# A change to a kernel

A Trainium2 kernel in raw Bass. Each change is traced through the code before it is run; then its result is given, and at the end why.

## The inputs

From the reference program:

~~~python
kernel_name = 'mk_vit_tower_d1_tok_img512_r4_0ab9c4'
~~~

The reference program's inputs, by name, type and shape:

~~~text
x: float32 [128, 3, 224, 224]
L0_tok_W: float32 [128, 2352]
L0_tok_b: float32 [128]
L0_tok_class_token: float32 [1, 128]
L0_tok_pos_embed: float32 [65, 128]
L0_attn_W_c: float32 [256, 128]
L0_ffn_ln_in_g: float32 [128]
L0_ffn_ln_in_b: float32 [128]
L0_ffn_router_w: float32 [128, 16]
L0_ffn_router_b: float32 [16]
L0_ffn_ew1: float32 [16, 128, 512]
L0_ffn_eb1: float32 [16, 512]
L0_ffn_ew2: float32 [16, 512, 128]
L0_ffn_eb2: float32 [16, 128]
L0_ffn_sw1: float32 [128, 256]
L0_ffn_sb1: float32 [256]
L0_ffn_sw2: float32 [256, 128]
L0_ffn_sb2: float32 [128]
L0_ffn_ff_ln_g: float32 [128]
L0_ffn_ff_ln_b: float32 [128]
L0_ffn_ff_w1: float32 [128, 512]
L0_ffn_ff_b1: float32 [512]
L0_ffn_ff_w2: float32 [512, 128]
L0_ffn_ff_b2: float32 [128]
~~~

## The kernel

This version passes the check below. Parts that the changes do not touch are left out, as marked.

~~~python
from contextlib import ExitStack
import numpy as np
import concourse.bass as bass
from concourse import mybir
F32 = mybir.dt.float32
F32R = mybir.dt.float32r
BF16 = mybir.dt.bfloat16
U32 = mybir.dt.uint32
I32 = mybir.dt.int32
ALU = mybir.AluOpType
ACT = mybir.ActivationFunctionType
AX = mybir.AxisListType
P = 128
D = 128
BATCH, CH, IMG, PATCH = 128, 3, 224, 28
NP = IMG // PATCH
SEQ = NP * NP
KROWS = CH * PATCH
PATCH_TILES = BATCH * SEQ // P
TILES = PATCH_TILES + 1
GT = 4
GTOK = GT * P
GIMG = GTOK // SEQ
GROUPS = PATCH_TILES // GT
TOKENS = TILES * P
E, DH, DS = 16, 512, 256
EC, SC = DH // P, DS // P
TOPK = 2
TEMP = 0.7
SHARED = 0.25
EPS = 1e-5
EROWS = 256
EH = EROWS // P
CAP = -(-TOKENS // EROWS) * EROWS + EROWS
EXPERT_TILES = (TOKENS * TOPK + E * (EROWS - 1)) // EROWS
SPARE_TILES = EXPERT_TILES - TOKENS * TOPK // EROWS
ZROWS = E * CAP + SPARE_TILES * EROWS
MAIN = 21
BLOCKS = ((0, 32), (32, 64), (64, KROWS))
EXTRA = PATCH - MAIN
W_TILES = -(-MAIN // 4)
FOURTH = 96
DVE_GAPS = [(0, 0), (0, 2), (0, 4), (1, 4), (1, 6), (1, 0), (1, 2)]
POOL_GAPS = [(0, 1), (0, 3), (0, 5), (0, 6), (0, 7), (1, 3), (1, 5), (1, 7), (1, 1)]
assert MAIN == len(BLOCKS) * EXTRA and MAIN % 4 == 1
QUADS = MAIN // 4
UNITS = QUADS + 1
HALVES = 2
HTOK, HIMG = GTOK // HALVES, GIMG // HALVES
N_LOADS = 18
EARLY = 7
SH_ORDER = list(range(GROUPS + 1))
C_ID, C_MASK, C_CLS, C_KEEP, C_IOTA, C_PREF, C_BASE, C_TILE = 0, 128, 192, 193, 194, 210, 338, 354
C_TOK, C_NONE = C_TILE + 1, C_TILE + 1 + TILES
C_CAP = C_NONE + 2
C_END = C_CAP + 2 * EH
ZW = D + 2
# ... lines 58 to 62 left out
V_LG, V_LB, V_FG, V_FB, V_TB = V_FB2 + 1, V_FB2 + 2, V_FB2 + 3, V_FB2 + 4, V_FB2 + 5
V_END = V_TB + 1
# ... lines 65 to 81 left out
def build(nc, consts, x, tok_w, tok_b, cls_tok, pos, w_c, ln_g, ln_b, r_w, r_b, ew1, eb1, ew2, eb2,
          sw1, sb1, sw2, sb2, f_g, f_b, fw1, fb1, fw2, fb2, out):
    with ExitStack() as ctx:
        def sb(name, shape, dt=F32):
            return ctx.enter_context(nc.sbuf_tensor(name, shape, dt))
        def sem(name):
            return ctx.enter_context(nc.semaphore(name))
        def dram(name, shape, dt=F32):
            return nc.dram_tensor(name, shape, dt, kind="Internal").ap()
# ... lines 91 to 115 left out
        XCOLS = GIMG * NP * IMG
        XZ = XCOLS // 4
# ... lines 118 to 122 left out
        carved = [0]
        def carve(n):
            carved[0] += n
            assert carved[0] <= 2 * XCOLS
            return region[:, carved[0] - n:carved[0]]
        W = EC * P
# ... lines 129 to 139 left out
        yout = [carve(EH * D).rearrange("p (h d) -> p h d", h=EH) for _ in range(2)]
        fw1_t = carve(DH)
        fw2_t = carve(EC * D).rearrange("p (c d) -> p c d", c=EC)
        r_res = carve(TILES * D)
        sh_res = carve(TILES * D)
        carved[0] = shared_with_stage3
        moe = carve(GT * D).rearrange("p (t d) -> p t d", t=GT)
        z4 = carve(GT * D).rearrange("p (t d) -> p t d", t=GT)
        h4T = carve(GTOK)
        ffs = carve(EC * GTOK).rearrange("p (c r) -> p c r", c=EC)
        assert carved[0] <= eh_at
        carved[0] = eh_at
        gat = [carve(GT * TOPK * D).rearrange("p (t k d) -> p t k d", t=GT, k=TOPK) for _ in range(2)]
# ... lines 153 to 166 left out
        def tm(name):
            return sb(name, [P, GT, D])
# ... lines 169 to 183 left out
        st = sb("st", [P, GT, 6])
        mv = sb("mv", [P, GT, 2])
        var1 = sb("var1", [P, GT])
        rstd1 = sb("rstd1", [P, GT])
        var2 = sb("var2", [P, 2 * GT])
        rstd2 = sb("rstd2", [P, 2 * GT])
        rs1 = sb("rs1", [P, GT])
        rs2 = sb("rs2", [P, GT])
        mx = sb("mx", [P, GT])
        sm = sb("sm", [P, GT])
        rsm = sb("rsm", [P, GT])
        st2 = sb("st2", [P, GT, 6])
        mv2 = sb("mv2", [P, GT, 2])
        gsm = sb("gsm", [P, GT])
# ... lines 198 to 204 left out
        m2 = sb("m2", [P, GT, E], BF16)
# ... lines 206 to 212 left out
        nt = sb("nt", [P, E])
# ... lines 214 to 225 left out
        bank = [ctx.enter_context(nc.psum_tensor(f"bank{i}", [P, 512], F32)) for i in range(8)]
        def tiles_of(b, w=D):
            return bank[b][:, 0:GT * w].rearrange("p (t d) -> p t d", t=GT)
# ... lines 229 to 231 left out
        SHU_BANK, SHD_BANK = (1, 6), (0, 2)
# ... lines 233 to 271 left out
        shu_done, shu_used, shr_ready = sem("shu_done"), sem("shu_used"), sem("shr_ready")
        gat_loaded = [sem(f"gat_loaded{u}") for u in range(2)]
        fw_parts, h4l_ready, mix0_done = sem("fw_parts"), sem("h4l_ready"), sem("mix0_done")
        hth_ready, htl_ready = sem("hth_ready"), sem("htl_ready")
        u_done, u_used = sem("u_done"), sem("u_used")
        shd_done, mix_done = sem("shd_done"), sem("mix_done")
        var4_ready, rstd4_ready, z4_ready, tz_done, h4T_ready = (
            sem("var4_ready"), sem("rstd4_ready"), sem("z4_ready"), sem("tz_done"), sem("h4T_ready"))
        ffd_done, res_ready, out_ready, out_stored = (
            sem("ffd_done"), sem("res_ready"), sem("out_ready"), sem("out_stored"))
        wait_carried = sem("wait_carried")
        dve_step3 = sem("dve_step3")
        A_STEPS, R_STEPS = 7, 16
        FF_BANK = (0, 1, 2, 3)
        FFD_BANK = (4, 7)
        DVE_STEPS, DVE_STEPS3 = A_STEPS + R_STEPS, 2
        def bc(ap, shape):
            return ap.to_broadcast(shape)
        def groups(eng, first, last, body):
            assert (last - first) % 2 == 0
            with eng.Fori(0, (last - first) // 2) as i:
                for j in range(first, first + 2):
                    body(i * 2 + j, j % 2, i + j // 2)
        def one(body, g):
            body(g, g % 2, g // 2)
        def plain(eng):
            eng.sem_inc(wait_carried, 1)
        def sh_tiles(i):
            return GT if SH_ORDER[i] < GROUPS else 1
        def col(n):
            return cols[:, n:n + 1]
        def half(k, u):
            return xb[k].rearrange("p (u t x) -> p u t x", u=HALVES, x=PATCH)[:, u]
        def block_parts(k, u, n):
            lo, hi = BLOCKS[n]
            buf = half(k, u)
            hi = lo + P - FOURTH
            return buf[FOURTH:P, :, n * EXTRA:(n + 1) * EXTRA], buf[lo:hi, :, MAIN:PATCH]
        def zero_gap(eng, g, b, done):
            w = XCOLS // GIMG
            eng.memset(xb[g][2 * 32:FOURTH, b * w:(b + 1) * w], 0.0).then_inc(done, 1)
        def units_before(g, u):
            return g * (HALVES * UNITS) + u * UNITS
        def zero_tails(eng, first):
            eng.wait_ge(tail_ready, 1)
            with eng.Fori(0, E // 8) as e:
                rows = [eng.value_load(tail[0:1, bass.ds(e * 4 + (first + n), 1)], min_val=0, max_val=ZROWS - EROWS)
                        for n in range(4)]
                for row in rows:
                    eng.dma_start(z_rows[bass.ds(row, EROWS)].rearrange("(p h) d -> p h d", p=P), zsrc)\
                       .then_inc(tails_zeroed, 16)
        block = ctx.enter_context(nc.Block())
        @block.sync
        def _(sp):
            def load_x(g, k, u):
                for b in range(u * HIMG, (u + 1) * HIMG):
                    if isinstance(g, int) and g < 2:
                        for eng_zeroed, order in ((gap_zeroed_dve, DVE_GAPS), (gap_zeroed_pool, POOL_GAPS)):
                            if (g, b) in order:
                                sp.wait_ge(eng_zeroed, order.index((g, b)) + 1)
                    dst = xb[k][0:KROWS].rearrange("p (b n w) -> p b n w", b=GIMG, n=NP)[:, b]
                    for c in range(CH):
                        src = x[bass.ds(g * GIMG + b, 1), c].rearrange("o (n y) w -> y (o n) w", y=PATCH)
                        sp.dma_start(dst[c:KROWS:CH], src).then_inc(x_loaded[k][u], 16)
            def reload_x(g, k, u):
                sp.wait_ge(xact_ready, units_before(g - 2, u + 1))
                load_x(g, k, u)
            def stores(r, k, h, nt=GT):
                tile = r * GT - GT if nt == GT else PATCH_TILES
                sp.wait_ge(hT_ready, r + 1)
                sp.dma_start(ht_dram[:, bass.ds(tile, nt)],
                             hT[:, 0:nt * P].rearrange("p (t c) -> p t c", t=nt)).then_inc(hT_free, 16)
                sp.wait_ge(r_ready, r + 1)
                sp.dma_start(r_dram[:, bass.ds(tile, nt)], rr[:, 0:nt]).then_inc(r_free, 16)
# ... lines 346 to 355 left out
            def step(g, k, h, nt=GT):
                reload_x(g + 2, k, 0)
                stores(g - 1, 1 - k, h - 1 + k, nt)
                reload_x(g + 2, k, 1)
# ... lines 360 to 364 left out
            def load_ht(i):
                q, nt = SH_ORDER[i], sh_tiles(i)
                sp.wait_ge(hT_free, 16 * (q + 2) if nt == GT else 16)
                if i >= 2:
                    sp.wait_ge(htl_ready, i - 1)
                sp.dma_start(ht3[i % 2][:, 0:nt * P].rearrange("p (t c) -> p t c", t=nt),
                             ht_dram[:, q * GT:q * GT + nt]).then_inc(ht_loaded[i % 2], 16)
# ... lines 372 to 387 left out
            def expert_weights(j, n):
                ex = sp.value_load(ejc[0:1, bass.ds(j, 1)], min_val=0, max_val=E - 1)
                sp.wait_ge(w1l_ready, j - 3) if n >= 4 else None
                sp.dma_start(w1b[n % 4], ew1[bass.ds(ex, 1)].rearrange("o d h -> d (o h)")).then_inc(w1_loaded[n % 4], 16)
                sp.wait_ge(down_done, j - 3) if n >= 4 else None
                sp.dma_start(w2b[n % 4], ew2[bass.ds(ex, 1)].rearrange("o (c p) d -> p (o c) d", p=P))\
                  .then_inc(w2_loaded[n % 4], 16)
            def first_row(j):
                return sp.value_load(rowj[0:1, bass.ds(j, 1)], min_val=0, max_val=ZROWS - EROWS)
            def expert_rows(j, n, row=None):
                row = first_row(j) if row is None else row
                sp.wait_ge(dstf_ready, j - 3) if n >= 4 else None
                sp.dma_start(zin[n % 4], z_rows[bass.ds(row, EROWS)].rearrange("(p h) d -> p h d", p=P))\
                  .then_inc(zin_loaded[n % 4], 16)
            def expert_loads(j, n):
                expert_rows(j, n)
                expert_weights(j, n)
# ... lines 405 to 433 left out
            def store_out(q, nt=GT):
                sp.wait_ge(out_ready, q + 2)
                res = r_res.rearrange("p (t d) -> p t d", d=D)
                for t in range(nt):
                    if nt == GT:
                        dst = out[bass.ds(q * GIMG + 2 * t, 2), 1:SEQ + 1]
                    else:
                        dst = out[:, 0]
                    sp.dma_start(dst, res[:, bass.ds(q * GT + t, 1)].rearrange("p o d -> p (o d)"))\
                      .then_inc(out_stored, 16)
            def load_gat(q, k, nt=GT):
                if not (isinstance(q, int) and q < 2):
                    sp.wait_ge(mix_done, q - 1)
                src = y_tok[0:TOPK * TOKENS].rearrange("(p t k) d -> p t (k d)", p=P, k=TOPK)
                sp.dma_start(gat[k][:, 0:nt].rearrange("p t k d -> p t (k d)"), src[:, bass.ds(q * GT, nt)])\
                  .then_inc(gat_loaded[k], 16)
            def step3(q, k, h):
                load_gat(q + 4, k)
                store_out(q)
# ... lines 453 to 469 left out
        def _(act):
# ... lines 471 to 513 left out
            def take_patch(g):
                act.wait_ge(xunit_used, units_before(g, HALVES))
                act.activation(hF[:, :], pa[:, :], ACT.Identity, bias=col(V_TB)).then_inc(hF_ready, 1)
            def take_x(g):
                act.wait_ge(t2_done, g + 1)
                act.activation(xT, t2[:, :], ACT.Copy)
                act.activation(xs[:, :, 0:SEQ - 1], t2[:, :].rearrange("p (i s) -> p i s", s=SEQ)[:, :, 0:SEQ - 1],
                               ACT.Copy).then_inc(xT_ready, 1)
            def take_z(g, k, h, nt=GT):
                if not (isinstance(g, int) and g == 0):
                    act.wait_ge(hT_free, g * 16)
                act.wait_ge(t5_done, g + 1)
                act.activation(hT[:, 0:nt * P], t5[:, 0:nt * P], ACT.Identity, scale=col(V_LG), bias=col(V_LB))\
                   .then_inc(hT_ready, 1)
            def take_r(g, k, h, nt=GT):
                if not (isinstance(g, int) and g == 0):
                    act.wait_ge(r_free, g * 16)
                act.wait_ge(rs_ready, g + 1)
                for t in range(nt):
                    ins = act.activation(rr[:, t], h2[:, t], ACT.Identity, scale=rs1[:, t:t + 1], bias=rs2[:, t:t + 1])
                ins.then_inc(r_ready, 1)
            def take_s(g):
                act.wait_ge(smax_ready, g + 1)
                act.activation(s_t[:, :, :], s_t[:, :, :], ACT.Exp).then_inc(e_ready, 1)
            def route_b(g, nt=GT):
                act.wait_ge(gate_ready, g + 1)
                act.activation(d18[:, 0:nt], d18[:, 0:nt], ACT.Exp, scale=1.0 / TEMP).then_inc(gexp_ready, 1)
            def take_a(g):
                act.wait_ge(t3_done, g + 1)
                act.activation(aT[:, :], t3[:, :], ACT.Copy).then_inc(aT_ready, 1)
            def take_c(g):
                act.wait_ge(c_done, g + 1)
                act.activation(cT[:, :], c_ps[:, :], ACT.Copy).then_inc(cT_ready, 1)
            def take_w(g, nt=GT):
                act.wait_ge(w_done, g + 1)
                act.activation(th[:, 0:nt * P], w_ps[:, 0:nt * P], ACT.Tanh, scale=0.5).then_inc(th_ready, 1)
            def ht_high(i):
                w = sh_tiles(i) * P
                act.wait_ge(ht_loaded[i % 2], i // 2 * 16 + 16)
                if i >= 2:
                    act.wait_ge(shu_done, SC * (i - 1))
                act.activation(hth[i % 2][:, 0:w], ht3[i % 2][:, 0:w], ACT.Copy).then_inc(hth_ready, 1)
            def sh_silu(i):
                w = sh_tiles(i) * P
                for c in range(SC):
                    act.wait_ge(shu_done, SC * i + c + 1)
                    if i >= 2:
                        act.wait_ge(shd_done, i - 1)
                    act.activation(shs[i % 2][:, c, 0:w], bank[SHU_BANK[c]][:, 0:w], ACT.Silu, bias=col(V_SB1 + c))\
                       .then_inc(shu_used, 1)
            def shared(i):
                sh_silu(i)
                ht_high(i + 2)
            def exp_table():
                act.activation(spare[:, :], neghalf[:, 0:1], ACT.Exp)
            def body(g, k, h, ahead=2, nt=GT, fill=False):
                def high(lo, hi):
                    if ahead:
                        copy_units(g + 1, 1 - k, lo, hi)
                def high_next(lo, hi):
                    if ahead > 1:
                        copy_units(g + 2, k, lo, hi)
# ... lines 576 to 624 left out
            def take_in(j, n):
                act.wait_ge(h2l_ready, j - 1) if n > 1 else None
                act.wait_ge(tin_done, j + 1)
                act.activation(h2T[n % 2], bank[0][:, 0:EROWS], ACT.Identity, scale=col(V_LG), bias=col(V_LB))\
                   .then_inc(h2T_ready, 1)
            def silus(j, n, ahead=True):
                ex = act.value_load(ejc[0:1, bass.ds(j, 1)], min_val=0, max_val=E - 1)
                bias = [cols[:, bass.ds(ex * EC + c, 1)] for c in range(EC)]
                for c in range(EC):
                    if c == 2 and ahead:
                        take_in(j + 1, n + 1)
                    act.wait_ge(up_done, j * EC + c + 1)
                    act.activation(ehT[n % 2][:, c], bank[1 + c][:, 0:EROWS], ACT.Silu, bias=bias[c])\
                       .then_inc(eh_ready, 1)
# ... lines 639 to 649 left out
            for j in range(EXPERT_TILES - 4, EXPERT_TILES):
                silus(j, j, ahead=j + 1 < EXPERT_TILES)
            def silu3(n, b, dst, bias, w):
                act.wait_ge(u_done, n + 1)
                act.activation(dst[:, 0:w], bank[b][:, 0:w], ACT.Silu, bias=bias).then_inc(u_used, 1)
            def z_in(q, nt=GT):
                act.wait_ge(tz_done, q + 1)
                act.activation(h4T[:, 0:nt * P], bank[5][:, 0:nt * P], ACT.Identity, scale=col(V_FG), bias=col(V_FB))
                act.activation(h4h[:, 0:nt * P], bank[5][:, 0:nt * P], ACT.Identity, scale=col(V_FG), bias=col(V_FB))\
                   .then_inc(h4T_ready, 1)
            def ff_silu(q, n, nt=GT):
                for c in range(EC):
                    silu3(n + c, FF_BANK[c], ffs[:, c], col(V_FB1 + c), nt * P)
            ht_high(EARLY)
            ht_high(EARLY + 1)
            for i in range(EARLY, EARLY + 3):
                shared(i)
            z_in(0)
            for i in range(EARLY + 3, GROUPS - 1):
                shared(i)
            sh_silu(GROUPS - 1)
            sh_silu(GROUPS)
            def step3(q, k, h, z1=GT, now=GT):
                ff_silu(q, q * EC, now)
                if z1:
                    z_in(q + 1, z1)
            groups(act, 0, GROUPS - 2, step3)
            one(step3, GROUPS - 2)
            step3(GROUPS - 1, 1, GROUPS // 2 - 1, z1=1)
            step3(GROUPS, 0, GROUPS // 2, z1=0, now=1)
        @block.gpsimd
        def _(pool):
            pool.memset(neghalf[:, :], -0.5).then_inc(neghalf_set, 1)
            pool.wait_ge(neghalf_set, 1)
            for n in range(8):
                zero_gap(pool, *POOL_GAPS[n], gap_zeroed_pool)
            pool.wait_ge(wp_t, W_TILES)
            zero_gap(pool, *POOL_GAPS[8], gap_zeroed_pool)
            pool.wait_ge(gap_zeroed_pool, len(POOL_GAPS))
            def rstd(var_ready, n, dst, var, ready):
                pool.wait_ge(var_ready, n)
                pool.tensor_tensor(dst, var, neghalf[:, 0:var.shape[1]], ALU.pow).then_inc(ready, 1)
            pool.wait_ge(memset_done, 1)
            for u in range(2):
                at = E * CAP + u * EROWS
                pool.dma_start(z_rows[at:at + EROWS].rearrange("(p h) d -> p h d", p=P), zsrc).then_inc(z_free[u], 16)
            rstd(cls_var, 1, rstd1[:, 0:1], var1[:, 0:1], cls_rstd)
            def scatter(r, k, nt=GT):
                pool.wait_ge(z_ready, r + 1)
                pool.wait_ge(pos_ready, r + 1)
                plain(pool)
                for t in range(nt):
                    for s in range(TOPK):
                        n = t * TOPK + s
                        pool.indirect_dma_start(z_rows, bass.IndirectOffsetOnAxis(posg[k][:, n:n + 1], 0),
                                                z[k][:, t], None).then_inc(z_free[k], 16)
            def norms(g):
                rstd(var1_ready, g + 1, rstd1[:, :], var1[:, :], rstd1_ready)
                rstd(var2_ready, g + 1, rstd2[:, :], var2[:, :], rstd2_ready)
            def step(g, k, h):
                norms(g)
                scatter(g - 1, 1 - k)
            norms(0)
            norms(1)
            scatter(0, 0, 1)
            groups(pool, 2, GROUPS, step)
            rstd(var2_ready, GROUPS + 1, rstd2[:, :], var2[:, :], rstd2_ready)
            scatter(GROUPS - 1, 1)
            scatter(GROUPS, 0)
            def store_y(j, n):
                pool.wait_ge(yout_ready, j + 1)
                plain(pool)
                for i in range(EH):
                    pool.indirect_dma_start(y_tok, bass.IndirectOffsetOnAxis(dsti[n % 2][:, i:i + 1], 0),
                                            yout[n % 2][:, i], None).then_inc(y_free[n % 2], 16)
            store_y(0, 0)
            store_y(1, 1)
            with pool.Fori(1, EXPERT_TILES // 2) as i:
                for n in range(2):
                    store_y(i * 2 + n, n)
            def norms3(q, nt=GT):
                rstd(var4_ready, q + 1, rstd1[:, :], var1[:, :], rstd4_ready)
                res = r_res[:, bass.ds(q * GTOK, nt * D)].rearrange("p (t d) -> p t d", t=nt)
                pool.tensor_tensor(res, res, moe[:, 0:nt], ALU.add).then_inc(res_ready, 1)
            for q in range(2):
                norms3(q)
            with pool.Fori(2, GROUPS) as q:
                norms3(q)
            norms3(GROUPS, 1)
        @block.vector
        def _(dve):
            def move_block(g, k, h, u, n):
                if n == 0:
                    dve.wait_ge(x_loaded[k][u], h * (16 * HIMG * CH) + 16 * HIMG * CH)
                dst, src = block_parts(k, u, n)
                dve.tensor_copy(dst, src).then_inc(block_moved, 1)
# ... lines 746 to 779 left out
            def link(ins):
                n[0] += 1
                ins.then_inc(dve_setup, 1)
            def settle():
                dve.wait_ge(dve_setup, n[0])
# ... lines 785 to 791 left out
            settle()
            dve.tensor_scalar(var1[:, 0:1], mv[:, 0, 1:2], EPS, None, ALU.add).then_inc(cls_var, 1)
            dve.wait_ge(cls_rstd, 1)
            dve.tensor_scalar(xcls, hcls[:, :], mv[:, 0, 0:1], rstd1[:, 0:1], ALU.subtract, ALU.mult)\
# ... lines 796 to 799 left out
            settle()
            def stats(src, nt, st, mv, link, settle):
                for t in range(nt):
                    ins = dve.bn_stats(st[:, t], src(t))
                settle(link(ins))
                plain(dve)
                for t in range(nt):
                    ins = dve.bn_aggr(mv[:, t], st[:, t])
                settle(link(ins))
            def normalise(dst, src, mv, scale, nt):
                for t in range(nt):
                    ins = dve.tensor_scalar(dst[:, t, 0:D], src[:, t], mv[:, t, 0:1], scale[:, t:t + 1],
                                            ALU.subtract, ALU.mult)
                return ins
            mask3 = bc(mask.unsqueeze(1), [P, GT, SEQ])
            def attend_norm(g, k, link, settle):
                dve.wait_ge(h_ready, g + 1)
                stats(lambda t: h[k][:, t], GT, st, mv, link, settle)
                dve.tensor_scalar(var1[:, :], mv[:, :, 1], EPS, None, ALU.add).then_inc(var1_ready, 1)
            def shared_weights():
                dve.wait_ge(sh_loaded, 48)
                dve.tensor_copy(sw1h, sw1_t).then_inc(sw_high, 1)
                dve.tensor_scalar(sw2_t, sw2_t, SHARED, None, ALU.mult).then_inc(sw_parts, 1)
                dve.tensor_scalar(sbq[:, :], sbq[:, :], SHARED, None, ALU.mult).then_inc(sw_parts, 1)
                dve.wait_ge(sw_high, 1)
                dve.tensor_tensor(sw1l, sw1_t, sw1h, ALU.subtract).then_inc(sw_parts, 1)
            def ht_low(i):
                w = sh_tiles(i) * P
                dve.wait_ge(hth_ready, i + 1)
                dve.tensor_tensor(htl[i % 2][:, 0:w], ht3[i % 2][:, 0:w], hth[i % 2][:, 0:w], ALU.subtract).then_inc(htl_ready, 1)
            def sh_rows(i):
                q, nt = SH_ORDER[i], sh_tiles(i)
                dve.wait_ge(shd_done, i + 1)
                if i == 0:
                    dve.wait_ge(sw_parts, 3)
                dve.tensor_tensor(sh_res[:, q * GTOK:q * GTOK + nt * D].rearrange("p (t d) -> p t d", t=nt),
                                  tiles_of(SHD_BANK[i % 2])[:, 0:nt], bc(sbq[:, :].unsqueeze(1), [P, nt, D]), ALU.add)\
                   .then_inc(shr_ready, 1)
            def body(r, k, h_, nt=GT, attn=True, ahead=2, fill=False):
                m = [0]
                nk = nt * TOPK
                slot = r * nk - nk if nt == GT else PATCH_TILES * TOPK
                tile = r * GT - GT if nt == GT else PATCH_TILES
                def link(ins):
                    m[0] += 1
                    ins.then_inc(dve_step, 1)
                    return m[0]
                def settle(n):
                    dve.wait_ge(dve_step, r * DVE_STEPS + n)
                def move(n):
                    if ahead:
                        move_block(r + 1, 1 - k, h_ + k, 1, n)
                def move_next(n):
                    if ahead > 1:
                        move_block(r + 2, k, h_ + 1, 0, n)
# ... lines 855 to 980 left out
            def tlink(ins):
                n[0] += 1
                ins.then_inc(tab_step, 1)
                dve.wait_ge(tab_step, n[0])
# ... lines 985 to 996 left out
            dve.scalar_tensor_tensor(out=ejt[:, 1:2], in0=ejt[:, 0:1], scalar=float(CAP), in1=tj[:, :], op0=ALU.mult,
                                     op1=ALU.add).then_inc(ejt_ready, 1)
            dve.wait_ge(tej_done, 1)
            tlink(dve.tensor_scalar(ejc[:, :], bank[6][0:1, 0:EXPERT_TILES], float(E - 1), None, ALU.min))
# ... lines 1001 to 1004 left out
            dve.wait_ge(tab_ready, 1)
            def rows_out(j, n, h_):
                ex = dve.value_load(ejc[0:1, bass.ds(j, 1)], min_val=0, max_val=E - 1)
                bias = eb2_rows[:, bass.ds(ex * D, D)]
                if n > 1:
                    dve.wait_ge(y_free[n % 2], h_ * (16 * EH))
                dve.wait_ge(dstf_ready, j + 1)
                dve.tensor_tensor(dsti[n % 2][:, :], dstf[:, bass.ds(j * EH, EH)],
                                  cst[:, C_CAP + n % 2 * EH:C_CAP + (n % 2 + 1) * EH], ALU.min)
                dve.wait_ge(down_done, j + 1)
                dve.tensor_tensor(yout[n % 2], bank[5 + n % 2][:, 0:EROWS].rearrange("p (h d) -> p h d", h=EH),
                                  bc(bias.unsqueeze(1), [P, EH, D]), ALU.add).then_inc(yout_ready, 1)
            def split_w1(j, n, h):
                dve.wait_ge(up_done, j * EC - EC) if n > 1 else None
                dve.wait_ge(w1_loaded[n % 4], h * 16 + 16)
                dve.tensor_copy(w1h[n % 2], w1b[n % 4]).then_inc(w1h_ready, 1)
                dve.wait_ge(w1h_ready, j + 1)
                dve.tensor_tensor(w1l[n % 2], w1b[n % 4], w1h[n % 2], ALU.subtract).then_inc(w1l_ready, 1)
            def split_rows(j, n):
                dve.wait_ge(up_done, j * EC - EC) if n > 1 else None
                dve.wait_ge(h2T_ready, j + 1)
                dve.tensor_copy(h2h[n % 2], h2T[n % 2]).then_inc(h2h_ready, 1)
                dve.scalar_tensor_tensor(out=dstf[:, bass.ds(j * EH, EH)].unsqueeze(2), in0=zin[n % 4][:, :, D + 1:ZW],
                                         scalar=ejb[:, bass.ds(j, 1)], in1=zin[n % 4][:, :, D:D + 1],
                                         op0=ALU.is_equal, op1=ALU.add).then_inc(dstf_ready, 1)
                dve.wait_ge(h2h_ready, j + 1)
                dve.tensor_tensor(h2l[n % 2], h2T[n % 2], h2h[n % 2], ALU.subtract).then_inc(h2l_ready, 1)
            def step2(j, n, q=0):
                static = isinstance(j, int)
                if not static or j + 1 < EXPERT_TILES:
                    split_rows(j + 1, n + 1)
                if not static or j + 2 < EXPERT_TILES:
                    split_w1(j + 2, n + 2, q + (n + 2) // 4)
                if n >= 1 and not (static and j > EXPERT_TILES):
                    rows_out(j - 1, n - 1, q * 2 + (n - 1) // 2)
# ... lines 1040 to 1048 left out
            def fb2_rows(g, nt=GT):
                dve.wait_ge(r_loaded, g * 16 + 16)
                res = r_res[:, bass.ds(g * GTOK, nt * D)].rearrange("p (t d) -> p t d", t=nt)
                dve.tensor_tensor(res, res, bc(fbq[:, :].unsqueeze(1), [P, nt, D]), ALU.add)
# ... lines 1053 to 1061 left out
            for j in range(EXPERT_TILES - 4, EXPERT_TILES + 1):
                step2(j, j)
            def add_rows(q, k, s, nt, done):
                for t in range(nt):
                    sh = sh_res[:, bass.ds(q * GTOK + t * D, D)]
                    w = w_all[:, bass.ds(q * (GT * TOPK) + (t * TOPK + s), 1)]
                    ins = dve.scalar_tensor_tensor(out=moe[:, t], in0=gat[k][:, t, TOPK - 1 - s], scalar=w,
                                                   in1=sh if s == 0 else moe[:, t], op0=ALU.mult, op1=ALU.add)
                ins.then_inc(done, 1)
            def mix0(q, k, h_, nt=GT):
                dve.wait_ge(gat_loaded[k], h_ * 16 + 16)
                if not (isinstance(q, int) and q == 0):
                    dve.wait_ge(z4_ready, q)
                    dve.wait_ge(res_ready, q)
                add_rows(q, k, 0, nt, mix0_done)
            def step_of(q, at):
                dve.wait_ge(dve_step3, q * DVE_STEPS3 + at)
            def mix1(q, k, h_, nt=GT):
                dve.wait_ge(mix0_done, q + 1)
                add_rows(q, k, 1, nt, mix_done)
            def mix_stats(q, nt=GT):
                dve.wait_ge(mix_done, q + 1)
                for t in range(nt):
                    ins = dve.bn_stats(st[:, t], moe[:, t])
                ins.then_inc(dve_step3, 1)
            def norm(q, nt=GT):
                step_of(q, 1)
                plain(dve)
                for t in range(nt):
                    ins = dve.bn_aggr(mv[:, t], st[:, t])
                ins.then_inc(dve_step3, 1)
                step_of(q, 2)
                dve.tensor_scalar(var1[:, 0:nt], mv[:, 0:nt, 1], EPS, None, ALU.add).then_inc(var4_ready, 1)
            def h4_low(q, nt=GT):
                dve.wait_ge(h4T_ready, q + 1)
                dve.tensor_tensor(h4l[:, 0:nt * P], h4T[:, 0:nt * P], h4h[:, 0:nt * P], ALU.subtract).then_inc(h4l_ready, 1)
            def z_out(q, nt=GT):
                dve.wait_ge(rstd4_ready, q + 1)
                if not (isinstance(q, int) and q == 0):
                    dve.wait_ge(tz_done, q)
                normalise(z4, moe, mv, rstd1, nt).then_inc(z4_ready, 1)
            def out3(q, k, nt=GT):
                dve.wait_ge(res_ready, q + 1)
                dve.wait_ge(ffd_done, q + 1)
                res = r_res[:, bass.ds(q * GTOK, nt * D)].rearrange("p (t d) -> p t d", t=nt)
                dve.tensor_tensor(res, tiles_of(FFD_BANK[k])[:, 0:nt], res, ALU.add).then_inc(out_ready, 1)
            def step3(q, k, h_, out=GT, m1=GT, m2=GT):
                if m1:
                    norm(q + 1, m1)
                    z_out(q + 1, m1)
                if out:
                    out3(q - 1, 1 - k, out)
                if m2:
                    mix0(q + 2, k, h_ + 1, m2)
                if m1:
                    h4_low(q + 1, m1)
                if m2:
                    mix1(q + 2, k, h_ + 1, m2)
                    mix_stats(q + 2, m2)
            dve.sem_inc(out_ready, 1)
            ht_low(EARLY)
            ht_low(EARLY + 1)
            for i in range(EARLY, EARLY + 3):
                ht_low(i + 2)
                if i > EARLY:
                    sh_rows(i - 1)
            dve.wait_ge(r_loaded, 16 * (GROUPS + 1))
            dve.wait_ge(shr_ready, EARLY)
            mix0(0, 0, 0)
            mix1(0, 0, 0)
            mix_stats(0)
            norm(0)
            z_out(0)
            for i in range(EARLY + 3, EARLY + 5):
                ht_low(i + 2)
                sh_rows(i - 1)
            h4_low(0)
            mix0(1, 1, 0)
            mix1(1, 1, 0)
            mix_stats(1)
            for i in range(EARLY + 5, GROUPS + 1):
                if i + 2 <= GROUPS:
                    ht_low(i + 2)
                sh_rows(i - 1)
            sh_rows(GROUPS)
            dve.wait_ge(shr_ready, GROUPS + 1)
# ... lines 1148 to 1155 left out
        def _(pe):
# ... lines 1157 to 1159 left out
            for s in range(MAIN):
                ins = pe.transpose(bank[s // 4][:, (s % 4) * P:(s % 4 + 1) * P], wlaid[:, :, s], ident)
                if s % 4 == 3 or s == MAIN - 1:
                    ins.then_inc(wp_t, 1)
            def patch(g, lo, hi):
                for n in range(lo, hi):
                    u, i = divmod(n, UNITS)
                    pe.wait_ge(xact_ready, units_before(g, u) + (i + 1))
                    out_cols = pa[:, u * HTOK:(u + 1) * HTOK]
                    for s in range(4 * i, min(4 * i + 4, MAIN)):
                        cols_in = xquad[i][:, s % 4 // 2, :, s % 2] if i < QUADS else xlast[:, :]
                        ins = pe.matmul(out_cols, wp[:, s], cols_in, start=s == 0, stop=s == MAIN - 1)
                    ins.then_inc(xunit_used, 1)
            def transposes(dst, src, nt, done):
                for t in range(nt):
                    ins = pe.transpose(dst(t), src(t), ident)
                ins.then_inc(done, 1)
            def scores(g):
                pe.wait_ge(xT_ready, g + 1)
                pe.wait_ge(dve_step, g * DVE_STEPS + H2_STEP)
                for t in range(GT):
                    ins = pe.matmul(s_ps[:, t], xT[:, t * P:(t + 1) * P],
                                    xs[:, 2 * t:2 * t + 2].rearrange("p i s -> p (i s)"), start=True, stop=True)
                ins.then_inc(s_done, 1)
            def context(g):
                pe.wait_ge(vp_ready, g + 1)
                pe.wait_ge(aT_ready, g + 1)
                for t in range(GT):
                    ins = pe.matmul(c_ps[:, t * P:(t + 1) * P], vp[:, t], aT[:, t * P:(t + 1) * P], start=True, stop=True)
                ins.then_inc(c_done, 1)
            def t_th(g, nt=GT):
                pe.wait_ge(th_ready, g + 1)
                transposes(lambda t: t4[:, t], lambda t: th[:, t * P:(t + 1) * P], nt, t4_done)
            def t_zz(g, k, nt=GT):
                pe.wait_ge(z_ready, g + 1)
                transposes(lambda t: t5[:, t * P:(t + 1) * P], lambda t: z[k][:, t, 0:D], nt, t5_done)
            def gates(g, k, nt=GT):
                pe.wait_ge(hT_ready, g + 1)
                for t in range(nt):
                    ins = pe.matmul(l_ps[:, t], hT[:, t * P:(t + 1) * P], rw[:, :], start=True, stop=True)
                ins.then_inc(l_done, 1)
            def ranks(g, nt=GT):
                pe.wait_ge(m2_ready, g + 1)
                pe.matmul(p_ps[:, 0:nt], pref[:, :], m2[:, 0:nt], start=True, stop=False)
                ins = pe.matmul(p_ps[:, nt], ones[:, :], m2[:, nt - 1], start=False, stop=nt == 1)
                for s in range(nt - 1):
                    if s == 0:
                        pe.matmul(p_ps[:, 1:nt], ones[:, :], m2[:, 0:nt - 1], start=False, stop=False)
                    else:
                        pe.matmul(p_ps[:, 1 + s:nt + 1], ones[:, :], m2[:, 0:nt - s], start=False, stop=False)
                if nt > 1:
                    ins = pe.matmul(p_ps[:, nt], ones[:, :], m2[:, 0], start=False, stop=True)
                ins.then_inc(p_done, 1)
            def sh_up(i):
                w = sh_tiles(i) * P
                pe.wait_ge(htl_ready, i + 1)
                terms = ((sw1h, hth), (sw1h, htl), (sw1l, hth))
                for c in range(SC):
                    if i > 0:
                        pe.wait_ge(shu_used, SC * (i - 1) + c + 1)
                    for n, (wt, v) in enumerate(terms):
                        ins = pe.matmul(bank[SHU_BANK[c]][:, 0:w], wt[:, c * P:(c + 1) * P], v[i % 2][:, 0:w],
                                        start=n == 0, stop=n == len(terms) - 1)
                    ins.then_inc(shu_done, 1)
            def sh_down(i):
                pe.wait_ge(shu_used, SC * (i + 1))
                if i >= 2:
                    pe.wait_ge(shr_ready, i - 1)
                for t in range(sh_tiles(i)):
                    for c in range(SC):
                        ins = pe.matmul(bank[SHD_BANK[i % 2]][:, t * P:(t + 1) * P], shs[i % 2][:, c, t * P:(t + 1) * P],
                                        sw2_t[:, c], start=c == 0, stop=c == SC - 1)
                ins.then_inc(shd_done, 1)
            def body(g, k, h, ahead=True, nt=GT, fill=False):
                def patches(lo, hi):
                    if ahead:
                        patch(g + 1, lo, hi)
# ... lines 1237 to 1302 left out
            def t_in(j, n, h):
                pe.wait_ge(zin_loaded[n % 4], h * 16 + 16)
                if n > 0:
                    pe.wait_ge(h2T_ready, j)
                for i in range(EH):
                    ins = pe.transpose(bank[0][:, i * P:(i + 1) * P], zin[n % 4][:, i, 0:D], ident)
                ins.then_inc(tin_done, 1)
            def up(j, n, h):
                pe.wait_ge(h2l_ready, j + 1)
                pe.wait_ge(w1l_ready, j + 1)
                terms = ((w1h, h2h), (w1h, h2l), (w1l, h2h))
                for c in range(EC):
                    if n > 0:
                        pe.wait_ge(eh_ready, j * EC + (c + 1 - EC))
                    for i, (w, v) in enumerate(terms):
                        ins = pe.matmul(bank[1 + c][:, 0:EROWS], w[n % 2][:, c * P:(c + 1) * P], v[n % 2],
                                        start=i == 0, stop=i == len(terms) - 1)
                    ins.then_inc(up_done, 1)
            def down(j, n, h):
                pe.wait_ge(w2_loaded[n % 4], h * 16 + 16)
                if n > 1:
                    pe.wait_ge(yout_ready, j - 1)
                pe.wait_ge(eh_ready, j * EC + EC)
                for i in range(EH):
                    for c in range(EC):
                        ins = pe.matmul(bank[5 + n % 2][:, i * P:(i + 1) * P], ehT[n % 2][:, c, i * P:(i + 1) * P],
                                        w2b[n % 4][:, c], start=c == 0, stop=c == EC - 1)
                ins.then_inc(down_done, 1)
            def step2(j, n, h, first=0):
                if not (isinstance(j, int) and j + 1 >= EXPERT_TILES):
                    t_in(j + 1, n + 1, h + (n % 4 + 1) // 4)
                if not (isinstance(j, int) and j >= EXPERT_TILES):
                    up(j, n, h)
                if n - 1 >= first and not (isinstance(j, int) and j > EXPERT_TILES):
                    down(j - 1, n - 1, h - (n % 4 == 0))
            pe.wait_ge(shr_ready, EARLY)
            t_in(0, 0, 0)
            for j in range(4):
# ... lines 1341 to 1346 left out
            def in_parts(dst, c, terms, nt):
                for i, (w, v) in enumerate(terms):
                    ins = pe.matmul(dst, w[:, c * P:(c + 1) * P], v[:, 0:nt * P], start=i == 0, stop=i == len(terms) - 1)
                ins.then_inc(u_done, 1)
            def t_z(q, nt=GT):
                pe.wait_ge(z4_ready, q + 1)
                transposes(lambda t: bank[5][:, t * P:(t + 1) * P], lambda t: z4[:, t], nt, tz_done)
            def ff_up(q, nt=GT):
                pe.wait_ge(h4l_ready, q + 1)
                for c in range(EC):
                    in_parts(bank[FF_BANK[c]][:, 0:nt * P], c, ((fw1h, h4h), (fw1h, h4l), (fw1l, h4h)), nt)
            def ff_down(q, k, nt=GT):
                if not (isinstance(q, int) and q == 0):
                    pe.wait_ge(out_ready, q)
                for c in range(EC):
                    pe.wait_ge(u_used, q * EC + c + 1)
                    for t in range(nt):
                        ins = pe.matmul(bank[FFD_BANK[k]][:, t * P:(t + 1) * P], ffs[:, c, t * P:(t + 1) * P], fw2_t[:, c],
                                        start=c == 0 and t == 0, stop=c == EC - 1 and t == nt - 1)
                ins.then_inc(ffd_done, 1)
            pe.wait_ge(w3_loaded, 48)
            pe.wait_ge(fw_parts, 1)
            pe.wait_ge(yout_ready, EXPERT_TILES)
            for i in range(EARLY, EARLY + 3):
                sh_up(i)
                if i > EARLY:
# ... lines 1373 to 1375 left out
                sh_up(i)
                sh_down(i - 1)
            sh_down(GROUPS)
            pe.wait_ge(shr_ready, GROUPS + 1)
            def step3(q, k, h, z1=GT, now=GT):
                ff_up(q, now)
                if z1:
                    t_z(q + 1, z1)
                ff_down(q, k, now)
            step3(0, 0, 0)
            groups(pe, 1, GROUPS - 1, step3)
            step3(GROUPS - 1, 1, GROUPS // 2 - 1, z1=1)
            step3(GROUPS, 0, GROUPS // 2, z1=0, now=1)
_INS = ["x", "L0_tok_W", "L0_tok_b", "L0_tok_class_token", "L0_tok_pos_embed", "L0_attn_W_c", "L0_ffn_ln_in_g",
        "L0_ffn_ln_in_b", "L0_ffn_router_w", "L0_ffn_router_b", "L0_ffn_ew1", "L0_ffn_eb1", "L0_ffn_ew2", "L0_ffn_eb2",
        "L0_ffn_sw1", "L0_ffn_sb1", "L0_ffn_sw2", "L0_ffn_sb2", "L0_ffn_ff_ln_g", "L0_ffn_ff_ln_b", "L0_ffn_ff_w1",
        "L0_ffn_ff_b1", "L0_ffn_ff_w2", "L0_ffn_ff_b2"]
def kernel(**inputs):
# ... lines 1394 to 1401 left out
    for name, a in arrays.items():
        args.append(nc.dram_tensor(name, a.shape, _mybir.dt.from_np(a.dtype), kind="ExternalInput").ap())
    out = nc.dram_tensor("out_0", (BATCH, SEQ + 1, D), _mybir.dt.float32, kind="ExternalOutput").ap()
# ... lines 1405 to 1408 left out
~~~

## The check

Each version is built for the chip and then run in the instruction-level simulator with its race detector on. The run must end, and the outputs must be finite and agree with the reference within bounds. A version can fail by a data race, a semaphore race, a deadlock, NaN or inf, wrong values, a read of memory that it has not written, or a refusal by the build. The simulator fills memory that was never written with NaN and refuses most reads of bytes that still belong to an earlier tile. The race detector takes semaphore waits and drains, with what follows from them, as order. Queue order serves between TensorE's matmuls and transposes, except in the row-tile case below; on another engine it does not order a compute instruction's write after an earlier compute instruction's read, whatever the distance. It also counts as data races, when nothing orders them, two engines on one PSUM bank and 32-partition quadrant, reads included; two matmuls from different row tiles of one tiling mode into one bank and quadrant; and two Pool instructions in which different Q7 cores both read or both write the same 16 partitions, the cores being counted from each operand's start partition. A wait on an engine's compute instruction covers its earlier compute instructions. Most reads of SBUF or PSUM bytes last written under another tensor's name are refused, padding included.

## Change 1, to the kernel above

~~~diff
--- before.py
+++ after.py
@@ -143,7 +143,7 @@
         r_res = carve(TILES * D)
         sh_res = carve(TILES * D)
         carved[0] = shared_with_stage3
-        moe = carve(GT * D).rearrange("p (t d) -> p t d", t=GT)
+        moe = [carve(GT * D).rearrange("p (t d) -> p t d", t=GT) for _ in range(2)]
         z4 = carve(GT * D).rearrange("p (t d) -> p t d", t=GT)
         h4T = carve(GTOK)
         ffs = carve(EC * GTOK).rearrange("p (c r) -> p c r", c=EC)
@@ -188,6 +188,7 @@
         var2 = sb("var2", [P, 2 * GT])
         rstd2 = sb("rstd2", [P, 2 * GT])
         rs1 = sb("rs1", [P, GT])
+        nmr = sb("nmr", [P, GT])
         rs2 = sb("rs2", [P, GT])
         mx = sb("mx", [P, GT])
         sm = sb("sm", [P, GT])
@@ -275,8 +276,8 @@
         hth_ready, htl_ready = sem("hth_ready"), sem("htl_ready")
         u_done, u_used = sem("u_done"), sem("u_used")
         shd_done, mix_done = sem("shd_done"), sem("mix_done")
-        var4_ready, rstd4_ready, z4_ready, tz_done, h4T_ready = (
-            sem("var4_ready"), sem("rstd4_ready"), sem("z4_ready"), sem("tz_done"), sem("h4T_ready"))
+        var4_ready, rstd4_ready, nmr_ready, z4_ready, tz_done, h4T_ready = (
+            sem("var4_ready"), sem("rstd4_ready"), sem("nmr_ready"), sem("z4_ready"), sem("tz_done"), sem("h4T_ready"))
         ffd_done, res_ready, out_ready, out_stored = (
             sem("ffd_done"), sem("res_ready"), sem("out_ready"), sem("out_stored"))
         wait_carried = sem("wait_carried")
@@ -657,26 +658,40 @@
                 act.activation(h4T[:, 0:nt * P], bank[5][:, 0:nt * P], ACT.Identity, scale=col(V_FG), bias=col(V_FB))
                 act.activation(h4h[:, 0:nt * P], bank[5][:, 0:nt * P], ACT.Identity, scale=col(V_FG), bias=col(V_FB))\
                    .then_inc(h4T_ready, 1)
-            def ff_silu(q, n, nt=GT):
-                for c in range(EC):
+            def z_norm(q, k, nt=GT):
+                act.wait_ge(nmr_ready, q + 1)
+                if not (isinstance(q, int) and q == 0):
+                    act.wait_ge(tz_done, q)
+                for t in range(nt):
+                    ins = act.activation(z4[:, t], moe[k][:, t], ACT.Identity, scale=rstd1[:, t:t + 1], bias=nmr[:, t:t + 1])
+                ins.then_inc(z4_ready, 1)
+            def ff_silu(q, n, lo, hi, nt=GT):
+                for c in range(lo, hi):
                     silu3(n + c, FF_BANK[c], ffs[:, c], col(V_FB1 + c), nt * P)
             ht_high(EARLY)
             ht_high(EARLY + 1)
             for i in range(EARLY, EARLY + 3):
                 shared(i)
+            z_norm(0, 0)
             z_in(0)
-            for i in range(EARLY + 3, GROUPS - 1):
+            for i in range(EARLY + 3, EARLY + 6):
+                shared(i)
+            z_norm(1, 1)
+            for i in range(EARLY + 6, GROUPS - 1):
                 shared(i)
             sh_silu(GROUPS - 1)
             sh_silu(GROUPS)
-            def step3(q, k, h, z1=GT, now=GT):
-                ff_silu(q, q * EC, now)
+            def step3(q, k, h, z2=GT, z1=GT, now=GT):
+                ff_silu(q, q * EC, 0, 1, now)
+                if z2:
+                    z_norm(q + 2, k, z2)
+                ff_silu(q, q * EC, 1, EC, now)
                 if z1:
                     z_in(q + 1, z1)
             groups(act, 0, GROUPS - 2, step3)
-            one(step3, GROUPS - 2)
-            step3(GROUPS - 1, 1, GROUPS // 2 - 1, z1=1)
-            step3(GROUPS, 0, GROUPS // 2, z1=0, now=1)
+            step3(GROUPS - 2, 0, GROUPS // 2 - 1, z2=1)
+            step3(GROUPS - 1, 1, GROUPS // 2 - 1, z2=0, z1=1)
+            step3(GROUPS, 0, GROUPS // 2, z2=0, z1=0, now=1)
         @block.gpsimd
         def _(pool):
             pool.memset(neghalf[:, :], -0.5).then_inc(neghalf_set, 1)
@@ -727,15 +742,14 @@
             with pool.Fori(1, EXPERT_TILES // 2) as i:
                 for n in range(2):
                     store_y(i * 2 + n, n)
-            def norms3(q, nt=GT):
+            def norms3(q, k, h, nt=GT):
+                if not (isinstance(q, int) and q == 0):
+                    pool.wait_ge(z4_ready, q)
                 rstd(var4_ready, q + 1, rstd1[:, :], var1[:, :], rstd4_ready)
                 res = r_res[:, bass.ds(q * GTOK, nt * D)].rearrange("p (t d) -> p t d", t=nt)
-                pool.tensor_tensor(res, res, moe[:, 0:nt], ALU.add).then_inc(res_ready, 1)
-            for q in range(2):
-                norms3(q)
-            with pool.Fori(2, GROUPS) as q:
-                norms3(q)
-            norms3(GROUPS, 1)
+                pool.tensor_tensor(res, res, moe[k][:, 0:nt], ALU.add).then_inc(res_ready, 1)
+            groups(pool, 0, GROUPS, norms3)
+            norms3(GROUPS, 0, 0, 1)
         @block.vector
         def _(dve):
             def move_block(g, k, h, u, n):
@@ -1065,59 +1079,55 @@
                 for t in range(nt):
                     sh = sh_res[:, bass.ds(q * GTOK + t * D, D)]
                     w = w_all[:, bass.ds(q * (GT * TOPK) + (t * TOPK + s), 1)]
-                    ins = dve.scalar_tensor_tensor(out=moe[:, t], in0=gat[k][:, t, TOPK - 1 - s], scalar=w,
-                                                   in1=sh if s == 0 else moe[:, t], op0=ALU.mult, op1=ALU.add)
+                    ins = dve.scalar_tensor_tensor(out=moe[k][:, t], in0=gat[k][:, t, TOPK - 1 - s], scalar=w,
+                                                   in1=sh if s == 0 else moe[k][:, t], op0=ALU.mult, op1=ALU.add)
                 ins.then_inc(done, 1)
-            def mix0(q, k, h_, nt=GT):
+            def mix(q, k, h_, nt=GT):
                 dve.wait_ge(gat_loaded[k], h_ * 16 + 16)
-                if not (isinstance(q, int) and q == 0):
-                    dve.wait_ge(z4_ready, q)
-                    dve.wait_ge(res_ready, q)
+                if not (isinstance(q, int) and q < 2):
+                    dve.wait_ge(z4_ready, q - 1)
+                    dve.wait_ge(res_ready, q - 1)
                 add_rows(q, k, 0, nt, mix0_done)
+                dve.wait_ge(mix0_done, q + 1)
+                add_rows(q, k, 1, nt, mix_done)
+                dve.wait_ge(mix_done, q + 1)
+                for t in range(nt):
+                    ins = dve.bn_stats(st[:, t], moe[k][:, t])
+                ins.then_inc(dve_step3, 1)
             def step_of(q, at):
                 dve.wait_ge(dve_step3, q * DVE_STEPS3 + at)
-            def mix1(q, k, h_, nt=GT):
-                dve.wait_ge(mix0_done, q + 1)
-                add_rows(q, k, 1, nt, mix_done)
-            def mix_stats(q, nt=GT):
-                dve.wait_ge(mix_done, q + 1)
-                for t in range(nt):
-                    ins = dve.bn_stats(st[:, t], moe[:, t])
-                ins.then_inc(dve_step3, 1)
             def norm(q, nt=GT):
                 step_of(q, 1)
                 plain(dve)
+                if not (isinstance(q, int) and q == 0):
+                    dve.wait_ge(nmr_ready, q)
                 for t in range(nt):
                     ins = dve.bn_aggr(mv[:, t], st[:, t])
                 ins.then_inc(dve_step3, 1)
                 step_of(q, 2)
                 dve.tensor_scalar(var1[:, 0:nt], mv[:, 0:nt, 1], EPS, None, ALU.add).then_inc(var4_ready, 1)
+            def shift(q, nt=GT):
+                dve.wait_ge(rstd4_ready, q + 1)
+                dve.scalar_tensor_tensor(out=nmr[:, 0:nt], in0=mv[:, 0:nt, 0], scalar=-1.0, in1=rstd1[:, 0:nt],
+                                         op0=ALU.mult, op1=ALU.mult).then_inc(nmr_ready, 1)
             def h4_low(q, nt=GT):
                 dve.wait_ge(h4T_ready, q + 1)
                 dve.tensor_tensor(h4l[:, 0:nt * P], h4T[:, 0:nt * P], h4h[:, 0:nt * P], ALU.subtract).then_inc(h4l_ready, 1)
-            def z_out(q, nt=GT):
-                dve.wait_ge(rstd4_ready, q + 1)
-                if not (isinstance(q, int) and q == 0):
-                    dve.wait_ge(tz_done, q)
-                normalise(z4, moe, mv, rstd1, nt).then_inc(z4_ready, 1)
             def out3(q, k, nt=GT):
                 dve.wait_ge(res_ready, q + 1)
                 dve.wait_ge(ffd_done, q + 1)
                 res = r_res[:, bass.ds(q * GTOK, nt * D)].rearrange("p (t d) -> p t d", t=nt)
                 dve.tensor_tensor(res, tiles_of(FFD_BANK[k])[:, 0:nt], res, ALU.add).then_inc(out_ready, 1)
             def step3(q, k, h_, out=GT, m1=GT, m2=GT):
+                if m2:
+                    mix(q + 2, k, h_ + 1, m2)
+                    norm(q + 2, m2)
                 if m1:
-                    norm(q + 1, m1)
-                    z_out(q + 1, m1)
+                    h4_low(q + 1, m1)
                 if out:
                     out3(q - 1, 1 - k, out)
                 if m2:
-                    mix0(q + 2, k, h_ + 1, m2)
-                if m1:
-                    h4_low(q + 1, m1)
-                if m2:
-                    mix1(q + 2, k, h_ + 1, m2)
-                    mix_stats(q + 2, m2)
+                    shift(q + 2, m2)
             dve.sem_inc(out_ready, 1)
             ht_low(EARLY)
             ht_low(EARLY + 1)
@@ -1127,18 +1137,16 @@
                     sh_rows(i - 1)
             dve.wait_ge(r_loaded, 16 * (GROUPS + 1))
             dve.wait_ge(shr_ready, EARLY)
-            mix0(0, 0, 0)
-            mix1(0, 0, 0)
-            mix_stats(0)
+            mix(0, 0, 0)
             norm(0)
-            z_out(0)
+            shift(0)
             for i in range(EARLY + 3, EARLY + 5):
                 ht_low(i + 2)
                 sh_rows(i - 1)
             h4_low(0)
-            mix0(1, 1, 0)
-            mix1(1, 1, 0)
-            mix_stats(1)
+            mix(1, 1, 0)
+            norm(1)
+            shift(1)
             for i in range(EARLY + 5, GROUPS + 1):
                 if i + 2 <= GROUPS:
                     ht_low(i + 2)
@@ -1355,15 +1363,16 @@
                 pe.wait_ge(h4l_ready, q + 1)
                 for c in range(EC):
                     in_parts(bank[FF_BANK[c]][:, 0:nt * P], c, ((fw1h, h4h), (fw1h, h4l), (fw1l, h4h)), nt)
-            def ff_down(q, k, nt=GT):
-                if not (isinstance(q, int) and q == 0):
+            def ff_down(q, k, lo, hi, nt=GT):
+                if lo == 0 and not (isinstance(q, int) and q == 0):
                     pe.wait_ge(out_ready, q)
-                for c in range(EC):
+                for c in range(lo, hi):
                     pe.wait_ge(u_used, q * EC + c + 1)
                     for t in range(nt):
                         ins = pe.matmul(bank[FFD_BANK[k]][:, t * P:(t + 1) * P], ffs[:, c, t * P:(t + 1) * P], fw2_t[:, c],
                                         start=c == 0 and t == 0, stop=c == EC - 1 and t == nt - 1)
-                ins.then_inc(ffd_done, 1)
+                if hi == EC:
+                    ins.then_inc(ffd_done, 1)
             pe.wait_ge(w3_loaded, 48)
             pe.wait_ge(fw_parts, 1)
             pe.wait_ge(yout_ready, EXPERT_TILES)
@@ -1379,9 +1388,10 @@
             pe.wait_ge(shr_ready, GROUPS + 1)
             def step3(q, k, h, z1=GT, now=GT):
                 ff_up(q, now)
+                ff_down(q, k, 0, EC // 2, now)
                 if z1:
                     t_z(q + 1, z1)
-                ff_down(q, k, now)
+                ff_down(q, k, EC // 2, EC, now)
             step3(0, 0, 0)
             groups(pe, 1, GROUPS - 1, step3)
             step3(GROUPS - 1, 1, GROUPS // 2 - 1, z1=1)
~~~

### Trace

1. Hunks in order.
- `moe` becomes two carved buffers, so z4, h4T and ffs move up by GT*D = 512 columns, under `assert carved[0] <= eh_at`.
- `nmr` [P, 4] and the semaphore `nmr_ready` are new.
- ACT gains `z_norm`, which writes z4 from moe[k], rstd1 and nmr. `ff_silu` takes a chunk range, and `z_norm(q + 2)` sits between chunk 0 and chunks 1..3.
- Pool's `norms3` takes k, waits `z4_ready` >= q and runs under `groups`.
- DVE: `mix` joins mix0, mix1 and mix_stats. `shift` writes nmr, `z_out` goes, and step3 is reordered.
- PE: `ff_down` is split at EC // 2, with `t_z(q + 1)` between the halves.

2. Constants: SEQ = 64, PATCH_TILES = 64, GROUPS = 16, TILES = 65, EC = 512/128 = 4, EARLY = 7. The region is 2*XCOLS columns, with XCOLS = 8*8*224 = 14336. The values of `eh_at` and `shared_with_stage3` are left out, so the space sum cannot be formed. The four carves now take 1024 + 512 + 512 + 2048 = 4096 columns against 3584. `nmr` adds 16 bytes per partition.

3. Operand legality. `z_norm` uses `scale=rstd1[:, t:t + 1], bias=nmr[:, t:t + 1]`, both [P,1] in SBUF, as `take_r` does with rs1 and rs2; an ACTIVATE takes pointer scale and bias. `shift` computes (mean * -1) * rstd into [P, nt], so z4 = moe*rstd - mean*rstd, the same normalisation as before. The values hold.

4. Are rstd1 and nmr overwritten under a reader? For q = 1, Pool runs `pool.wait_ge(z4_ready, q)` with 1 before the rstd, so z_norm(0) has finished with rstd1 and nmr. z_norm(0) itself waited `nmr_ready` >= 1, so shift(0) has finished reading rstd1. shift(1) waits `rstd4_ready` >= 2, which comes after that Pool wait, so nmr is free too. For the symbolic q = 0 the wait is >= 0 and is met at once. Closed by the Pool wait.

5. mv, var1 and st. norm(1) waits `dve.wait_ge(nmr_ready, q)` = 1 before bn_aggr rewrites mv, and shift(0) was the last mv reader. var1 was read by Pool's rstd(0), and shift(0) waited on `rstd4_ready` >= 1 earlier on DVE. st was read by bn_aggr of norm(0), whose completion `step_of(q, 2)` awaited. moe[k] for q = 2 waits `z4_ready` >= 1 and `res_ready` >= 1, which cover ACT's and Pool's reads of group 0. These close.

6. Prologue progress. DVE runs ht_low through 11, then mix(0), norm(0), shift(0), so nmr_ready = 1. ACT reaches z_norm(0) after shared(9), whose ht_high(11) needs only sh_up(9). z4_ready becomes 1, t_z(0) can run (its PE call is in left-out lines 1373-1375, presumably, since z_in(0) waits `tz_done` >= 1), and z_in(0) follows. DVE's ht_low(12), ht_low(13), h4_low(0), mix(1), norm(1), shift(1) come next. Pool's rstd(1) has its z4_ready 1. ACT's shared(10..12) needs ht_low up to 12, which DVE did before mix(1). z_norm(1) then waits nmr_ready >= 2 and tz_done >= 1. Nothing circular so far: z4_ready = 2.

7. First loop trip, q = 0, is the place to test. PE's step3(0):
- `ff_up(0)` needs h4l_ready >= 1, met; u_done climbs to 4.
- `ff_down(q, k, 0, EC // 2, now)` covers c = 0 and c = 1, with `pe.wait_ge(u_used, q * EC + c + 1)`: u_used >= 1, then u_used >= 2.
- only then `t_z(1)`, which raises tz_done to 2.

ACT's step3(0):
- `ff_silu(q, q * EC, 0, 1, now)` does c = 0 only: u_used = 1.
- `z_norm(2, 0)`: waits nmr_ready >= 3, then `act.wait_ge(tz_done, q)` with its own q = 2, so tz_done >= 2.
- only then chunks 1..3, which would raise u_used to 2, 3, 4.

8. Does some other increment break this? u_used is raised in `silu3` alone among the printed lines, and silu3 is called only by ff_silu; n = q*EC in `act.wait_ge(u_done, n + 1)` fits a count from 0. tz_done is raised by `t_z`, once per group: group 0 before the loop, group q+1 inside step3(q). Could t_z(1) already have run in the left-out prologue? step3(0, 0, 0) calls t_z(1) itself, and the unchanged z_in(1) waits tz_done >= 2 for that very transpose; a second earlier call would shift every count. So tz_done is 1 when ACT arrives.

9. The cycle: PE waits u_used >= 2, which ACT posts after z_norm(2). ACT waits tz_done >= 2, which PE posts after that wait. Each engine issues its own waits in order, so neither can pass. DVE does not help: its step3(0) runs mix(2) (z4_ready >= 1, res_ready >= 1), norm(2) and h4_low(1), and h4_low(1) needs h4T_ready >= 2 from z_in(1), which is behind ACT's stuck z_norm. nmr_ready for group 2 is also behind h4_low(1), as `shift(q + 2, m2)` is last in the step: ACT in fact stops first on nmr_ready >= 3.

10. That is a second cycle on its own: shift(2) follows h4_low(1); h4_low(1) needs z_in(1); z_in(1) follows z_norm(2) on ACT; z_norm(2) needs nmr_ready >= 3 from shift(2). It does not rest on PE at all. For q = 1 and later the same pattern would recur, but the first trip never ends.

11. Weighing. No race appears in the new rstd1, nmr, mv or moe handovers. The assertion on `eh_at` cannot be checked from printed lines and remains a small chance of a build refusal. The two wait cycles in trip q = 0 are certain on every schedule. The forecast is a deadlock in the first step of stage 3.

Verdict before the run: it deadlocks (chance of passing: 3 in 100).

### Result

The version deadlocked.

~~~text
DeadlockException: Deadlock detected!
simulate(): machine quiescent with 42 timeline(s) still parked — deadlock:
  core 0 I-2760: parked on SemWait { wait: SyncWait { sync_type: semaphore, id: 220, ant_name: Some("nmr_ready"), wait_mode: sem_ge_reg, wait_value: None, wait_reg: Some("Activation_tmp_2756") }, receive_overhead_ns: 4 }
  core 0 I-3085: parked on SemWait { wait: SyncWait { sync_type: semaphore, id: 221, ant_name: Some("z4_ready"), wait_mode: sem_ge_reg, wait_value: None, wait_reg: Some("Pool_tmp_3070") }, receive_overhead_ns: 8 }
  core 0 I-4978: parked on SemWait { wait: SyncWait { sync_type: semaphore, id: 223, ant_name: Some("h4T_ready"), wait_mode: sem_ge_imm, wait_value: Some(2), wait_reg: None }, receive_overhead_ns: 7 }
  core 0 I-6677: parked on SemWait { wait: SyncWait { sync_type: semaphore, id: 215, ant_name: Some("u_used"), wait_mode: sem_ge_imm, wait_value: Some(2), wait_reg: None }, receive_overhead_ns: 29 }
[cut]
~~~

## Trying a fix

Steps 9 and 10 name both cycles: ACT parks on `nmr_ready`, DVE on `h4T_ready` 2, PE on `u_used` 2, Pool on `z4_ready`. With `z_norm(q + 2)` kept ahead of `z_in(q + 1)` on ACT, the repair must put `shift` before `h4_low` and raise `u_used` twice before `z_norm`; either edit alone leaves one cycle.

~~~diff
--- before.py
+++ after.py
@@ -683,8 +683,8 @@
             sh_silu(GROUPS)
             def step3(q, k, h, z2=GT, z1=GT, now=GT):
-                ff_silu(q, q * EC, 0, 1, now)
+                ff_silu(q, q * EC, 0, EC // 2, now)
                 if z2:
                     z_norm(q + 2, k, z2)
-                ff_silu(q, q * EC, 1, EC, now)
+                ff_silu(q, q * EC, EC // 2, EC, now)
                 if z1:
                     z_in(q + 1, z1)
@@ -1123,10 +1123,9 @@
                     mix(q + 2, k, h_ + 1, m2)
                     norm(q + 2, m2)
+                    shift(q + 2, m2)
                 if m1:
                     h4_low(q + 1, m1)
                 if out:
                     out3(q - 1, 1 - k, out)
-                if m2:
-                    shift(q + 2, m2)
             dve.sem_inc(out_ready, 1)
             ht_low(EARLY)
~~~

`u_used` reaches q*EC + 2 before `z_norm(q + 2)`, so PE gets to `t_z(q + 1)`; `shift(q + 2)` needs only Pool, whose `z4_ready` count of q + 2 comes from the previous ACT step. `z_in(q + 1)` still follows all four chunks, which keeps h4T, h4h and h4l safe. No count or space total changes. The left-out carves around `moe` and the left-out DVE tail are the remaining risk, and a small one. Chance of passing: 88 in 100.

The patched version passed the check.

The run confirms that both wait cycles are gone and no race followed in the simulator; no chip ran it. It cures the fault and keeps both splits. In the new order `z_norm` follows two chunks, and `shift` makes DVE await Pool's rstd before `h4_low` and `out3`. "comes from the previous ACT step" fails at q = 0, where the prologue's `z_norm(1, 1)` posts it. "must" is too strong for the second edit: with `shift` moved, splitting PE's `ff_down` after chunk 0 would also let `t_z(q + 1)` run once `u_used` has been raised once (not run). The left-out DVE tail stays unread; no other place needs mending.

## Why change 1 failed

The deciding rule comes from the code: each engine meets its waits in program order, so a post placed behind a wait that depends on it never comes. Before the change, `z_out(q + 1)` on DVE awaited `rstd4_ready` and the transpose of the group before. ACT's chunks stood behind no wait for a later group's normalisation, and PE ran `t_z(q + 1)` before `ff_down(q)`, so ahead of its waits on `u_used`. A chip would hang too; the Trainium skill's page on hangs names unsatisfiable semaphore waits as a cause (not run).

The trace in hindsight. Steps 9 and 10 decided it. Step 10's cycle is the one reported; the `tz_done` cycle of steps 7 to 9 stands in the code but was never reached, since ACT stops one wait earlier, as step 9 says.

Step 6 is false in "ht_high(11) needs only sh_up(9)": it also waits `ht_loaded[1]` >= 96 (11 // 2 * 16 + 16).

Step 6 guessed the prologue's `t_z(0)` in left-out lines, and step 9 took DVE's call of `step3(0)` from left-out lines; DVE's park inside stage 3 bears both out. The run also settles step 11's doubt about `eh_at`: the version built. The patched version has neither cycle, and its pass agrees with step 11's finding of no race in the rstd1, nmr, mv and moe handovers.

To carry over. When a software-pipelined stage is moved to another engine one group further ahead, trace the first loop trip on every engine and check that no count the stage awaits is posted behind a wait that itself depends on that stage.
